# A change to a kernel

A Trainium2 kernel in raw Bass for eight cores. Each change is traced through the code before it is run; then its result is given, and at the end why.

## The inputs

The reference program's inputs, by name, type and shape, before any split over the cores:

~~~text
x: float32 [2, 128, 256]
ctx_1024: float32 [2, 2048, 128]
L0_xattn_Wq: float32 [256, 2048]
L0_xattn_Wk: float32 [128, 2048]
L0_xattn_Wv: float32 [128, 2048]
L0_xattn_Wo: float32 [2048, 256]
L0_xattn_gq: float32 [128]
L0_xattn_gk: float32 [128]
L0_attn_w_in: float32 [256, 768]
L0_attn_b_in: float32 [768]
L0_attn_w_out: float32 [256, 256]
L0_attn_b_out: float32 [256]
L0_ffn_w1: float32 [1024, 256]
L0_ffn_b1: float32 [1024]
L0_ffn_ln_g: float32 [1024]
L0_ffn_ln_b: float32 [1024]
L0_ffn_w2: float32 [256, 1024]
L0_ffn_b2: float32 [256]
L1_xattn_Wq: float32 [256, 256]
L1_xattn_bq: float32 [256]
L1_xattn_Wk: float32 [128, 256]
L1_xattn_bk: float32 [256]
L1_xattn_Wv: float32 [128, 256]
L1_xattn_bv: float32 [256]
L1_xattn_Wkv_dca: float32 [128, 512]
L1_xattn_bkv_dca: float32 [512]
L1_xattn_qn_w: float32 [16]
L1_xattn_qn_b: float32 [16]
L1_xattn_kn_w: float32 [16]
L1_xattn_kn_b: float32 [16]
L1_xattn_kn_dca_w: float32 [16]
L1_xattn_kn_dca_b: float32 [16]
L1_xattn_Wo: float32 [256, 256]
L1_xattn_bo: float32 [256]
L1_attn_qkv: float32 [256, 768]
L1_attn_o_proj: float32 [256, 256]
L1_attn_gamma: float32 [256]
L1_attn_beta: float32 [256]
L1_ffn_router_w: float32 [16, 256]
L1_ffn_expert_bias: float32 [16]
L1_ffn_gate_proj: float32 [16, 256, 224]
L1_ffn_up_proj: float32 [16, 256, 224]
L1_ffn_down_proj: float32 [16, 224, 256]
~~~

## The kernel

This version passes the check below. Parts that the changes do not touch are left out, as marked.

~~~python
from contextlib import ExitStack
import numpy as np
import concourse.bass as bass
from concourse import mybir
F32 = mybir.dt.float32
F32R = mybir.dt.float32r
BF16 = mybir.dt.bfloat16
ALU = mybir.AluOpType
ACT = mybir.ActivationFunctionType
AX = mybir.AxisListType
P = 128
EPS = 1e-5
def build(nc, a, out):
    B, S, D = a["x"].shape
    KV = a["ctx_1024"].shape[1]
    C = a["ctx_1024"].shape[2]
    H = 16
    HD0 = a["L0_xattn_gq"].shape[0]
    NC = KV // P
    KC = D // P
    G = 4
    NG = H // G
    R = out.shape[0]
    assert S == P and C == P and HD0 == P
    ctx = ExitStack()
    with ctx:
# ... lines 27 to 30 left out
        ps = ctx.enter_context(nc.psum_tensor("ps", [P, 8, 512], F32))
        ident = sb("ident", [P, P])
# ... lines 33 to 42 left out
        KB = 1024
# ... lines 44 to 47 left out
        def at(name, offset, shape, dt=F32):
            size = int(np.prod(shape[1:])) * mybir.dt.size(dt)
            assert offset + size <= ARENA
            return nc.alloc_sbuf_tensor_at(name, shape, dt, offset=base + int(offset))
# ... lines 52 to 68 left out
        gains = sb("gains", [P, 2])
# ... lines 70 to 89 left out
        HD = D // H
        QUAD_ROWS = 32
# ... lines 92 to 106 left out
        SA_VW = HD + 2
# ... lines 108 to 142 left out
        ff_stats = sb("ff_stats", [P, B, 2, 6])
        ff_mv = sb("ff_mv", [P, B, 2])
# ... lines 145 to 153 stand in the diff
        UNITS = H // QUAD * NC
        TILE = P // HD
        KBLOCKS = H // TILE * NC // 4
        TBLOCKS = NC // 4
# ... lines 158 to 161 left out
        VW = HD + 1
# ... lines 163 to 170 left out
        xb_rk = at("xb_rk", 104 * KB, [P, TBLOCKS, P])
        xb_rk_hi = at("xb_rk_hi", 100 * KB, [P, TBLOCKS, P], F32R)
        xb_rk_lo = at("xb_rk_lo", 102 * KB, [P, TBLOCKS, P], F32R)
        xb_sq = [at("xb_sq0", 96 * KB, [P, 4, 512]), at("xb_sq1", 88 * KB, [P, 4, 512])]
# ... lines 175 to 181 stand in the diff
        xb_vec = sb("xb_vec", [P, 6, HD])
        xb_gain = sb("xb_gain", [P, 2, HD])
# ... lines 184 to 186 left out
        xb_bd = at("xb_bd", 14 * KB, [P, 2 * D])
        xb_wo = at("xb_wo", 8 * KB, [P, KC, D])
# ... lines 189 to 198 stand in the diff
        xb_o = at("xb_o", 107 * KB, [P, D])
        xb_pdT = at("xb_pdT", 108 * KB, [P, KC, S])
        xb_qfT = at("xb_qfT", 109 * KB, [P, KC, S])
        xb_oh = at("xb_oh", 110 * KB, [P, H // QUAD * S])
        xb_kd = at("xb_kd", 100 * KB, [P, 2 * D])
        xb_kdm = at("xb_kdm", 62 * KB, [P, 2 * D])
        xb_kdT = at("xb_kdT", 40 * KB, [P, KC, P])
        xb_pd = at("xb_pd", 41 * KB, [P, D])
        xb_bkv = at("xb_bkv", 42 * KB, [P, 2 * D])
# ... lines 208 to 213 left out
        def quarter(ap, r):
            return ap.rearrange("p (g r n) -> p g r n", r=4, n=P)[:, :, r, :]
        def v_heads(c):
            return xb_v[:, c:c + 2, HD - 1:HD - 1 + H * VW].rearrange("p c (h d) -> p c h d", d=VW)[:, :, :, 0:HD]
        def heads(ap):
# ... lines 219 to 225 stand in the diff
        sb_g = at("sb_g", 10 * KB, [P, 2, D])
        sb_h = at("sb_h", 64 * KB, [P, D])
        sb_hT = at("sb_hT", 65 * KB, [P, KC, S])
        sb_wT = [at("sb_wqT", 106 * KB, [P, KC, D]), at("sb_wkT", 108 * KB, [P, KC, D]), at("sb_wvT", 62 * KB, [P, KC, D])]
        SB_BANKS = (3, 2, 3, 7, 3)
        sb_qk = at("sb_qk", 188 * KB, [P, KC, D])
        sb_vo = at("sb_vo", 190 * KB, [P, KC, D])
# ... lines 233 to 238 left out
        E = a["L1_ffn_router_w"].shape[0]
        TOP = 4
        EI = a["L1_ffn_gate_proj"].shape[2]
        IC = 2
# ... lines 243 to 252 stand in the diff
        mo_s = at("mo_s", 74 * KB, [R, E])
        mo_gt = at("mo_gt", 75 * KB, [R, E, E])
        mo_eq = at("mo_eq", 76 * KB, [R, E, E])
# ... lines 256 to 267 stand in the diff
            "ctx_rest_loaded": "DMA: its other chunks",
            "wk_loaded": "DMA: Wk of the first quarter of the heads",
            "wk2_loaded": "DMA: Wk of the second quarter",
            "wq_loaded": "DMA: Wq of the first half of the heads",
# ... lines 272 to 345 left out
            "ff_silu": "ACT: their silu",
            "ff_gelu": "ACT: their gelu",
            "ff_lnvar": "DVE: mean and variance of the inner layernorm",
            "ff_lnrstd": "Pool: its 1/deviation",
# ... lines 350 to 357 stand in the diff
            "xb_bk_done": "ACT: it in SBUF, the bank is read",
            "xb_k_psum": "TensorE: a block of centred k, transposed",
            "xb_k_sq": "ACT: its squares",
            "xb_k_kept": "ACT: the block with its bias in SBUF, its bank is read",
# ... lines 362 to 369 left out
            "xb_v_done": "ACT: them in SBUF, the bank is read",
            "xb_const": "Pool: the constants around v, then the order of the experts",
            "xb_q_psum": "TensorE: q, centred",
            "xb_q_sq": "ACT: its squares",
# ... lines 374 to 388 stand in the diff
            "xb_oT_psum": "TensorE: half of the heads transposed",
            "xb_oT_done": "DVE: them in SBUF",
            "xb_last_psum": "TensorE: the next step for the last rows, in the bank that holds no sums",
            "xb_last_copied": "DVE: that result (k and q one after the other) in SBUF",
# ... lines 393 to 396 left out
            "xb_pd_exp": "ACT: the exponentials of those",
            "xb_pd_done": "DVE: their probabilities",
            "xb_od_done": "DVE: their part of the heads with v's bias, bank 1 is read",
            "sb_w_loaded": "DMA: the single-headed attention's weights",
            "sb_w_psum": "TensorE: Wq, Wk or Wv of it transposed, then Wq times Wk transposed, then Wv times Wo",
            "sb_w_done": "ACT, for the last one DVE: that in SBUF, its bank is read",
            "sb_rstd_done": "Pool: the factor of its two norms",
            "sb_psum": "TensorE: its next product",
            "sb_act": "ACT: its next result",
            "sb_dve": "DVE: its next result",
            "mo_w_loaded": "DMA: the experts' gates and ups, five of the eight long ahead",
            "mo_down_loaded": "DMA: the experts' downs",
# ... lines 409 to 422 left out
        M = {name: sem(name) for name in semaphores}
        block = ctx.enter_context(nc.Block())
        @block.sync
        def _(sp):
            def load_context(first, last, loaded):
                sp.dma_start(ctx_nat[:, first:last, 0:C],
                             a["ctx_1024"][0].rearrange("(p c) d -> p c d", c=NC)[:, first:last, :]).then_inc(M[loaded], 16)
            half = H * HD0 // 2
            w_q = a["L0_xattn_Wq"].rearrange("(k p) n -> p k n", p=P)
            load_context(0, 4, "ctx_loaded")
            sp.dma_start(wk[:, 0:half // 2], a["L0_xattn_Wk"][:, 0:half // 2]).then_inc(M["wk_loaded"], 16)
            sp.dma_start(wk[:, half // 2:half], a["L0_xattn_Wk"][:, half // 2:half]).then_inc(M["wk2_loaded"], 16)
            sp.dma_start(x_sb[:, :, :], a["x"].rearrange("b s d -> s b d")).then_inc(M["x_loaded"], 16)
            sp.dma_start(wk[:, half:], a["L0_xattn_Wk"][:, half:]).then_inc(M["sa_w_loaded"], 16)
            load_context(4, NC, "ctx_rest_loaded")
            sp.dma_start(wq[:, :, 0:half], w_q[:, :, 0:half]).then_inc(M["wq_loaded"], 16)
            sp.dma_start(wq[:, :, half:], w_q[:, :, half:]).then_inc(M["wq2_loaded"], 16)
            sp.dma_start(causal[:, :], a["causal"]).then_inc(M["small_loaded"], 16)
            sp.dma_start(gains[:, 0:1], a["L0_xattn_gq"].rearrange("(p o) -> p o", o=1)).then_inc(M["small_loaded"], 16)
            sp.dma_start(gains[:, 1:2], a["L0_xattn_gk"].rearrange("(p o) -> p o", o=1)).then_inc(M["small_loaded"], 16)
# ... lines 443 to 447 left out
            def expert_weights(t, name, k):
                sp.dma_start(t[k][:, :, :, :].rearrange("p e k i -> p e (k i)"),
                             a[name][k * QUADS:(k + 1) * QUADS].rearrange("e (p k) i -> p e (k i)", k=KC)).then_inc(M["mo_w_loaded"], 16)
# ... lines 451 to 457 left out
            for j, name in enumerate(("qn_w", "qn_b", "kn_w", "kn_b", "kn_dca_w", "kn_dca_b")):
                sp.dma_start(xb_vec[:, j, :], a["L1_xattn_" + name].rearrange("(o n) -> o n", o=1).to_broadcast([P, HD])).then_inc(M["xb_wkv_loaded"], 16)
            sp.dma_start(xb_bq[:, :], a["L1_xattn_bq"].rearrange("(o n) -> o n", o=1).to_broadcast([P, D])).then_inc(M["xb_wkv_loaded"], 16)
            sp.dma_start(w_in[:, :, :], a["L0_attn_w_in"].rearrange("(k p) n -> p k n", p=P)).then_inc(M["sa_w_loaded"], 16)
            for j in range(KC):
                for q in range(P // QUAD_ROWS):
                    first = q % 2 * 2 * QUAD_ROWS + j * QUAD_ROWS
                    sp.dma_start(w_out[first:first + QUAD_ROWS, q // 2, :],
                                 a["L0_attn_w_out"][j * P + q * QUAD_ROWS:j * P + (q + 1) * QUAD_ROWS, :]).then_inc(M["sa_w_loaded"], 16)
# ... lines 467 to 477 left out
            for t, name in ((b1_all, "L0_ffn_b1"), (lng_all, "L0_ffn_ln_g"), (lnb_all, "L0_ffn_ln_b"), (b2_all, "L0_ffn_b2")):
                sp.dma_start(t[:, :], a[name].rearrange("(o n) -> o n", o=1).to_broadcast([P, a[name].shape[0]])).then_inc(M["ffb_loaded"], 16)
# ... lines 480 to 482 left out
            sp.dma_start_transpose(w2qT[:, :, :, :].rearrange("p o k n -> p (o k) n"), w2q[:, :, :].rearrange("p o i -> p (o i)")).then_inc(M["wqT_loaded"], 16)
# ... lines 484 to 506 stand in the diff
            sp.dma_start(xb_bd[:, :], a["L1_xattn_bkv_dca"].rearrange("(o n) -> o n", o=1).to_broadcast([P, 2 * D])).then_inc(last, 16)
            sp.dma_start(xb_wo[:, :, :], a["L1_xattn_Wo"].rearrange("(k p) n -> p k n", p=P)).then_inc(last, 16)
            sp.wait_ge(M["x_updated"], 3)
            sp.dma_start(xb_yd[:, :], a["ctx_1024"][0, KV - DCA:KV, :]).then_inc(last, 16)
            sp.dma_start(xb_wo_row[:, :], a["L1_xattn_bo"].rearrange("(o n) -> o n", o=1)).then_inc(last, 16)
            sp.dma_start(mo_bias[:, :], a["L1_ffn_expert_bias"].rearrange("(o n) -> o n", o=1).to_broadcast([P, E])).then_inc(M["mo_r_loaded"], 16)
# ... lines 513 to 531 stand in the diff
        @block.gpsimd
        def _(pool):
            links = [0]
            def chained(ins):
                links[0] += 1
                ins.then_inc(M["pool_chain"], 1)
                pool.wait_ge(M["pool_chain"], links[0])
# ... lines 539 to 547 left out
            for q in range(P // R):
                pool.tensor_copy(mo_sum[q * R:(q + 1) * R, :], ident[q * R:(q + 1) * R, q * R:(q + 1) * R]).then_inc(M["const_made"], 1)
# ... lines 550 to 578 left out
            for g in range(TBLOCKS):
                rows = head_rows[g * QUAD_ROWS:(g + 1) * QUAD_ROWS, :]
# ... lines 581 to 600 left out
                pool.tensor_tensor(quarter(xb_klo[b // 4][:, :], r), quarter(xb_k[b // 4][:, :], r), quarter(xb_khi[b // 4][:, :], r).bitcast(F32), ALU.subtract).then_inc(M["xb_k_low"], 1)
# ... lines 602 to 629 left out
        def _(act):
# ... lines 631 to 782 left out
            for b in range(B):
                act.wait_ge(M["ff_normed"], b + 1)
# ... lines 785 to 790 left out
            for b in range(B):
                for g in range(2):
                    act.wait_ge(M["ff_qT_psum"], 2 + 2 * b + g)
                    act.activation(ff_qT2[:, 4 * g:4 * g + 4, b * S:(b + 1) * S], ps[:, 4 + 2 * b + g, :], ACT.Copy).then_inc(M["ff_qT_done"], 1)
# ... lines 795 to 802 left out
            act.activation(xb_s32[:, 2, 0:H], xb_s32[:, 1, 0:H], ACT.Sqrt, scale=1.0 / HD, bias=eps2[:, 0:1]).then_inc(M["xb_q_sqrt"], 1)
# ... lines 804 to 817 stand in the diff
                    act.wait_ge(M["xb_pv_done"], m // 2 - PBUFS + 1)
                bank = SCORE_BANKS[m // 2 % 3]
                act.activation(xb_p[m // 2 % PBUFS][:, :, :], ps[:, bank:bank + 2, :], ACT.Exp, bias=xb_shift[:, 0:1]).then_inc(M["xb_p_done"], 1)
                if m == LAST_EXP:
                    act.wait_ge(M["xb_sd_centred"], 1)
                    act.activation(xb_pd[:, :], xb_pd[:, :], ACT.Exp, scale=SC).then_inc(M["xb_pd_exp"], 1)
            act.wait_ge(M["mo_psum"], 1)
            act.activation(mo_rT[:, :, :], ps[:, 2, 0:KC * E].rearrange("p (k e) -> p k e", k=KC), ACT.Copy).then_inc(M["mo_act"], 1)
            act.wait_ge(M["sb_psum"], 1)
            act.activation(sb_hT[:, :, :], ps[:, 0, 0:KC * S].rearrange("p (k s) -> p k s", k=KC), ACT.Copy).then_inc(M["sb_act"], 1)
            act.wait_ge(M["sb_psum"], 2)
            act.activation(sb_gT[:, :], ps[:, 1, 0:KC * R], ACT.Copy).then_inc(M["sb_act"], 1)
            act.wait_ge(M["sb_dve"], 2)
            act.activation(sb_s[:, :], sb_s[:, :], ACT.Exp, scale=float(D) ** -0.5, bias=sb_m[:, 1:2], accum_out=sb_m[:, 2:3]).then_inc(M["sb_act"], 1)
            act.wait_ge(M["sb_psum"], 4)
            act.activation(sb_pT[:, :], ps[:, 5, 0:R], ACT.Copy).then_inc(M["sb_act"], 1)
            act.wait_ge(M["sb_psum"], 5)
            act.activation(sb_oT[:, :, :], ps[:, 6, 0:KC * R].rearrange("p (k r) -> p k r", k=KC), ACT.Copy).then_inc(M["sb_act"], 1)
            act.wait_ge(M["xT_psum"], 4)
            act.activation(mo_xnT[:, :, :], ps[:, 0, 0:KC * R].rearrange("p (k r) -> p k r", k=KC), ACT.Copy).then_inc(M["mo_act"], 1)
            act.wait_ge(M["mo_centred"], 1)
            act.activation(mo_s[:, :], mo_s[:, :], ACT.Exp, accum_out=mo_m[:, 1:2]).then_inc(M["mo_act"], 1)
            def silu(k):
                act.wait_ge(M["mo_gu_psum"], k + 1)
                act.activation(mo_sg[:, k, :], ps[:, 3 + k, 0:EI], ACT.Silu).then_inc(M["mo_silu"], 1)
            def product_copy(k):
# ... lines 844 to 846 left out
                act.activation(mo_aT[:, k % 2, :, :], ps[0:IP, 1 - k % 2, 0:IC * P].rearrange("p (i n) -> p i n", i=IC), ACT.Copy).then_inc(M["mo_aT_done"], 1)
# ... lines 848 to 854 left out
        def _(dve):
            links = [0]
            def chained(ins):
                links[0] += 1
                ins.then_inc(M["dve_chain"], 1)
                dve.wait_ge(M["dve_chain"], links[0])
# ... lines 861 to 1097 left out
            for b in range(B):
                dve.wait_ge(M["ff_h_psum"], b + 1)
# ... lines 1100 to 1104 left out
            for b in range(B):
# ... lines 1106 to 1112 left out
                dve.scalar_tensor_tensor(out=ff_h2[:, b, :], in0=ff_h2[:, b, :], scalar=ff_rstd[:, b:b + 1], in1=lnb_all[:, :], op0=ALU.mult, op1=ALU.add).then_inc(M["ff_normed"], 1)
            dve.wait_ge(M["ff_normed"], B)
# ... lines 1115 to 1123 left out
            vec = lambda t, j, n=H: t[:, j, :].unsqueeze(1).to_broadcast([P, n, HD])
            dve.wait_ge(M["xb_q_sq"], 1)
            dve.tensor_reduce(xb_s32[:, 1, 0:H], heads(xb_t[:, :]), AX.X, ALU.add).then_inc(M["xb_q_ss"], 1)
            dve.wait_ge(M["xb_q_sqrt"], 1)
# ... lines 1128 to 1148 stand in the diff
            def last_rows(stage):
                if stage == 0:
                    dve.wait_ge(M["xb_last_psum"], 1)
                    dve.tensor_copy(xb_ydT[:, :, :], ps[:, 1, 0:DCA].unsqueeze(1).to_broadcast([P, 8, DCA])).then_inc(M["xb_last_copied"], 1)
                elif stage == 1:
                    dve.wait_ge(M["xb_last_psum"], 2)
                    chained(dve.tensor_tensor(xb_kd[:, :], ps[:, 1, :], xb_bd[:, :], ALU.add))
                    k, k2 = xb_kd[:, 0:D], xb_qk[:, :]
                    head_means(xb_d32[:, 0, :], heads(k), H)
                    chained(dve.tensor_tensor(heads(k), heads(k), per_head(xb_d32[:, 0, :], H), ALU.subtract))
                    chained(dve.tensor_tensor(k2, k, k, ALU.mult))
                    dve.tensor_reduce(xb_d32[:, 1, :], heads(k2), AX.X, ALU.add).then_inc(M["xb_kd_ss"], 1)
                elif stage == 5:
                    dve.wait_ge(M["xb_kd_rstd"], 1)
                    k = heads(xb_kd[:, 0:D])
                    chained(dve.tensor_tensor(k, k, per_head(xb_d32[:, 3, :], H), ALU.mult))
                    chained(dve.tensor_tensor(k, k, vec(xb_vec, 4), ALU.mult))
                    chained(dve.tensor_tensor(k, k, vec(xb_vec, 5), ALU.add))
                    dve.tensor_tensor(xb_kdm[:, :].rearrange("p (v h d) -> p v h d", h=8, d=HD), xb_kd[:, :].rearrange("p (v h d) -> p v h d", h=8, d=HD),
# ... lines 1168 to 1178 stand in the diff
                    dve.wait_ge(M["xb_pd_exp"], 1)
                    chained(dve.tensor_reduce(xb_d32[:, 1, :], pd, AX.X, ALU.add))
                    chained(dve.reciprocal(xb_d32[:, 2, :], xb_d32[:, 1, :]))
# ... lines 1182 to 1199 stand in the diff
            def joined(kc):
                r = slice(kc * P, (kc + 1) * P)
                dve.wait_ge(M["xb_od_done"], 1)
# ... lines 1203 to 1225 stand in the diff
                dve.wait_ge(M["y_psum"], 3 * B + b + 1)
                dve.tensor_tensor(x_sb[:, b, :], x_sb[:, b, :], ps[:, 3 + b, 0:D], ALU.add).then_inc(M["x_updated"], 1)
# ... lines 1228 to 1246 left out
            dve.wait_ge(M["mo_r_loaded"], 32)
# ... lines 1248 to 1250 left out
            dve.tensor_scalar(mo_s[:, :], mo_s[:, :], mo_m[:, 0:1], None, ALU.subtract).then_inc(M["mo_centred"], 1)
# ... lines 1252 to 1255 left out
            other = mo_s[:, :].unsqueeze(1).to_broadcast([R, E, E])
# ... lines 1257 to 1277 left out
        def _(pe):
# ... lines 1279 to 1342 left out
            def warm_up(n, bank=7):
                for _ in range(n):
                    pe.matmul(ps[:, bank, :], warm[:, :], warm[:, :].unsqueeze(1).to_broadcast([P, 4, P]), start=True, stop=True)
            def scores(i):
# ... lines 1347 to 1356 left out
                for t in range(2):
                    c = b * NC + 2 * c2 + t
                    bank = score_bank(i) + t
# ... lines 1360 to 1396 left out
            def weighted_sums(i):
# ... lines 1398 to 1404 left out
                for t in range(2):
                    c = b * NC + 2 * c2 + t
                    for h in range(G):
                        at = ps[:, 4 + 2 * (j % 2) + h // 2, (h % 2) * (C + 2):(h % 2) * (C + 2) + C + 1]
                        first = c2 == 0 and t == 0
# ... lines 1410 to 1489 left out
            def v_block(u):
# ... lines 1491 to 1494 left out
                for c in (2 * u, 2 * u + 1):
                    dst = ps[:, u % 2, c % 2 * D:(c % 2 + 1) * D]
# ... lines 1497 to 1515 left out
            for j in range(KC):
                pe.wait_ge(M["sa_qkT"], j + 1)
                pe.wait_ge(M["sa_km_done"], j + 1)
                for q in range(4):
                    rows = slice(q * QUAD_ROWS, (q + 1) * QUAD_ROWS)
# ... lines 1521 to 1535 left out
            for g in range(4):
                pe.wait_ge(M["sa_pT_done"], g + 1)
                for t in range(4):
                    first = (8 * (t // 2) + 2 * g + t % 2) * SA_VW
# ... lines 1540 to 1611 left out
            pe.wait_ge(M["sb_w_done"], 2)
# ... lines 1613 to 1617 left out
            pe.wait_ge(M["xb_k_norm"], KBLOCKS)
# ... lines 1619 to 1624 left out
            pe.wait_ge(M["sb_w_done"], 3)
# ... lines 1626 to 1629 left out
            last.then_inc(M["xb_q_psum"], 1)
# ... lines 1631 to 1686 stand in the diff
                    last = pe.matmul(ps[:, 1, :], xb_ydT[:, :, :].rearrange("p r k -> p (r k)"), xb_wd[:, :], start=True, stop=True)
# ... lines 1688 to 1739 stand in the diff
            output_part(1).then_inc(M["y_psum"], 1)
            pe.wait_ge(M["mo_r_loaded"], 32)
# ... lines 1742 to 1762 left out
            pe.transpose(ps[:, 5, 0:R], sb_s[:, :], ident[0:R, 0:R]).then_inc(M["sb_psum"], 1)
# ... lines 1764 to 1821 left out
def kernel(**inputs):
# ... lines 1823 to 1826 left out
    B, S, D = x.shape
    share = CORES // B
    rows = S // share
    nc = bacc.Bacc("TRN2", target_bir_lowering=False, num_devices=CORES)
    in_maps = []
    for core in range(CORES):
        b, first = core // share, core % share * rows
# ... lines 1834 to 1844 left out
~~~

## The check

Each version is built for the chip and then run in the instruction-level simulator with its race detector on. The run must end, and the outputs must be finite and agree with the reference within bounds. A version can fail by a data race, a semaphore race, a deadlock, NaN or inf, wrong values, a read of memory that it has not written, or a refusal by the build. The simulator fills memory that was never written with NaN and refuses most reads of bytes that still belong to an earlier tile.

## Change 1, to the kernel above

~~~diff
--- before.py
+++ after.py
@@ -145,9 +145,7 @@
         ff_rstd = sb("ff_rstd", [P, B])
         DCA = 16
         assert DCA == NC and B == 1
-        PAIRS = H // 2
         W = 3 * HD
-        PW = 2 * W
         EPS2 = 1e-6
         SC = float(HD) ** -0.5
         QUAD = 4
@@ -175,7 +173,6 @@
         xb_khi = [at("xb_khi0", 64 * KB, [P, NC * P], F32R), at("xb_khi1", 32 * KB, [P, NC * P], F32R)]
         xb_k = [at("xb_k0", 72 * KB, [P, NC * P]), at("xb_k1", 112 * KB, [P, NC * P])]
         xb_klo = [at("xb_klo0", 72 * KB, [P, NC * P], F32R), at("xb_klo1", 112 * KB, [P, NC * P], F32R)]
-        xb_kT = [at(f"xb_kT{n}", o * KB, [PW, NC * P], F32R) for n, o in enumerate((156, 164, 172, 180, 24, 64, 72, 88))]
         xb_v = at("xb_v", 44 * KB, [P, NC, HD + H * VW])
         xb_wq = at("xb_wq", 24 * KB, [P, KC, D])
         xb_bq = sb("xb_bq", [P, D])
@@ -189,10 +186,9 @@
         xb_wo_row = at("xb_wo_row", 103 * KB, [1, D])
         xb_p = [at(f"xb_p{i}", o * KB, [P, 2, QUAD * S]) for i, o in enumerate((0, 4, 96))]
         PBUFS = len(xb_p)
-        xb_qT2 = at("xb_qT2", 80 * KB, [PW, PAIRS, 2 * S], F32R)
+        xb_qhi = at("xb_qhi", 80 * KB, [P, 2, 2, S], F32R)
+        xb_qlo = at("xb_qlo", 82 * KB, [P, 2, 2, S], F32R)
         pair_mask = sb("pair_mask", [P, 2])
-        QT_BANKS = ((6, 0, 2), (7, 2, 4), (2, 4, 8))
-        xb_qn = at("xb_qn", 98 * KB, [P, PAIRS, 3, 2 * HD], F32R)
         xb_q = at("xb_q", 104 * KB, [P, D])
         xb_t = at("xb_t", 105 * KB, [P, D])
         xb_qk = at("xb_qk", 106 * KB, [P, D])
@@ -219,7 +215,8 @@
             return ap.rearrange("p (h d) -> p h d", d=HD)
         SCORE_BANKS = (4, 6, 2)
         BATCH = 4
-        LAST_BATCHES = {8: 0, 12: 1, 28: 6, 32: 8, 40: 11, 44: 12}
+        LAST_BATCHES = {8: 0, 12: 1, 24: 6, 28: 8, 44: 11, 48: 12}
+        HALF_UNITS = UNITS // 2
         LAST_EXP = 36
         sb_w = at("sb_w", 16 * KB, [P, KC, 3 * D])
         sb_wo = at("sb_wo", 22 * KB, [P, KC, D])
@@ -243,10 +240,10 @@
         IP = EI // IC
         QUADS = P // R
         GROUPS = E // QUADS
-        mo_gate = [at(f"mo_gate{k}", o * KB, [P, QUADS, KC, EI]) for k, o in enumerate((120, 134, 148, 33))]
-        mo_up = [at(f"mo_up{k}", o * KB, [P, QUADS, KC, EI]) for k, o in enumerate((127, 141, 112, 16))]
+        mo_gate = [at(f"mo_gate{k}", o * KB, [P, QUADS, KC, EI]) for k, o in enumerate((120, 134, 148, 88))]
+        mo_up = [at(f"mo_up{k}", o * KB, [P, QUADS, KC, EI]) for k, o in enumerate((127, 141, 24, 16))]
         mo_down = at("mo_down", 156 * KB, [IP, E, IC, D])
-        mo_r = at("mo_r", 119 * KB, [E, D])
+        mo_r = at("mo_r", 31 * KB, [E, D])
         mo_bias = at("mo_bias", 102.75 * KB, [P, E])
         mo_first = at("mo_first", 155 * KB, [P, E, E])
         mo_rT = at("mo_rT", 72 * KB, [P, KC, E])
@@ -256,12 +253,12 @@
         mo_rank = at("mo_rank", 77 * KB, [R, E])
         mo_sg = at("mo_sg", 78 * KB, [P, GROUPS, EI])
         mo_a = at("mo_a", 82 * KB, [P, GROUPS, EI])
-        mo_aT = at("mo_aT", 24 * KB, [IP, 2, IC, P])
-        mo_y = at("mo_y", 26 * KB, [P, D])
+        mo_aT = at("mo_aT", 67 * KB, [IP, 2, IC, P])
+        mo_y = at("mo_y", 70.5 * KB, [P, D])
         mo_m = sb("mo_m", [R, 3])
         mo_w = sb("mo_w", [P, GROUPS])
         mo_sum = sb("mo_sum", [P, R])
-        mo_xnT = at("mo_xnT", 27 * KB, [P, KC, R])
+        mo_xnT = at("mo_xnT", 71.5 * KB, [P, KC, R])
         semaphores = {
             "x_loaded": "DMA: x",
             "ctx_loaded": "DMA: the context's first four chunks",
@@ -350,8 +347,6 @@
             "ff_normed": "DVE: a sequence through the inner layernorm",
             "xb_wkv_loaded": "DMA: the second cross attention's weights of k and v, its gains and q's bias, then its weights of q",
             "xb_d_loaded": "DMA: the last rows, their weights, the output's and the biases of k and v everywhere",
-            "xb_kT0_loaded": "DMA: the first eight heads' k in stacked rows",
-            "xb_kT1_loaded": "DMA: the other heads' k in stacked rows",
             "xb_w_split": "DVE: the weights of k (centred) and v in high and low parts, then k's bias centred",
             "xb_q_ready": "DVE: q's gains times k's and the shift of the scores, then Wq and bq centred",
             "xb_bk_psum": "TensorE: k's bias in a column",
@@ -374,15 +369,13 @@
             "xb_q_ss": "DVE: their sums",
             "xb_q_sqrt": "ACT: the deviations",
             "xb_q_done": "DVE: q with its gains, for the last rows",
-            "xb_qk_high": "DVE: high part of q times k's gains",
-            "xb_qk_high2": "ACT: that part once more",
-            "xb_qk_low": "DVE: its low part",
-            "xb_qT_psum": "TensorE: pairs of heads of the stacked q transposed, in banks 6, 7 and 2",
-            "xb_qT_upper": "ACT: the first heads of those pairs in SBUF, by bank 6, 7, 2",
-            "xb_qT_lower": "DVE: their second heads in SBUF, by bank 7, 6, 2",
-            "xb_s_psum": "TensorE: two units' scores",
+            "xb_qk_done": "DVE: q times k's gains",
+            "xb_qT_psum": "TensorE: it transposed, eight heads in a bank's quarter",
+            "xb_qT_high": "DVE: eight heads' high part, even and odd heads apart",
+            "xb_qT_low": "DVE: their low part",
+            "xb_s_psum": "TensorE: four heads' scores with two chunks",
             "xb_p_done": "ACT: their exponentials, the banks are read",
-            "xb_pv_done": "TensorE: the units' sums, xb_p is read",
+            "xb_pv_done": "TensorE: their sums, xb_p is read",
             "xb_oh_done": "DVE: four heads' sums in SBUF, the bank is read",
             "xb_ohT_psum": "TensorE: them transposed",
             "xb_o_done": "DVE: four heads divided (their bank is read), or half of the heads added to the last rows' part",
@@ -484,23 +477,17 @@
             sp.wait_ge(M["y_psum"], 2)
             sp.dma_start(sb_w[:, :, :], a["L1_attn_qkv"].rearrange("(k p) n -> p k n", p=P)).then_inc(M["sb_w_loaded"], 16)
             sp.dma_start(sb_wo[:, :, :], a["L1_attn_o_proj"].rearrange("(k p) n -> p k n", p=P)).then_inc(M["sb_w_loaded"], 16)
-            def stack_keys(t, loaded):
-                def quadrant(j, part, n):
-                    sp.dma_start(xb_kT[t * TILE // 2 + n][j * QUAD_ROWS:(j + 1) * QUAD_ROWS, :].bitcast(F32),
-                                 part[n * QUAD_ROWS:(n + 1) * QUAD_ROWS, :].bitcast(F32)).then_inc(loaded, 16)
-                sp.wait_ge(M["xb_k_high"], (t + 1) * TBLOCKS)
-                for j, n in ((0, 0), (2, 1), (0, 1), (2, 0), (0, 2), (2, 3), (0, 3), (2, 2)):
-                    if t == 0 and n == 2 and j == 0:
-                        sp.wait_ge(M["ff_normed"], B)
-                    quadrant(j, xb_khi[t], n)
-                sp.wait_ge(M["xb_k_low"], (t + 1) * TBLOCKS)
-                for n in (2, 0, 3, 1):
-                    quadrant(1, xb_klo[t], n)
             sp.wait_ge(M["ff_h_done"], 1)
             last = M["xb_d_loaded"]
             for j, name in enumerate(("L1_xattn_bk", "L1_xattn_bv")):
                 sp.dma_start(xb_bkv[:, j * D:(j + 1) * D], a[name].rearrange("(o n) -> o n", o=1).to_broadcast([P, D])).then_inc(last, 16)
-            stack_keys(0, M["xb_kT0_loaded"])
+            def down_weights(first, last):
+                for e in range(first, last, 4):
+                    sp.dma_start(mo_down[:, e:e + 4, :, :].rearrange("p e i n -> p e (i n)"),
+                                 a["L1_ffn_down_proj"][e:e + 4].rearrange("e (p i) n -> p e (i n)", i=IC)).then_inc(M["mo_down_loaded"], 16)
+            sp.wait_ge(M["ff_normed"], B)
+            sp.wait_ge(M["ff_h_psum"], 1)
+            down_weights(0, E // 2)
             sp.wait_ge(M["xb_v_psum"], VBLOCKS)
             sp.wait_ge(M["xb_k_psum"], KBLOCKS)
             sp.dma_start(xb_wd[:, :], a["L1_xattn_Wkv_dca"]).then_inc(last, 16)
@@ -513,19 +500,14 @@
             sp.wait_ge(M["sb_w_psum"], 1)
             for j, name in enumerate(("L1_attn_gamma", "L1_attn_beta")):
                 sp.dma_start(sb_g[:, j, :], a[name].rearrange("(o n) -> o n", o=1).to_broadcast([P, D])).then_inc(M["sb_w_loaded"], 16)
-            sp.wait_ge(M["xb_kT0_loaded"], 12 * 16)
             sp.wait_ge(M["xb_q_psum"], 1)
-            stack_keys(1, M["xb_kT1_loaded"])
             sp.wait_ge(M["sb_w_psum"], 5)
             expert_weights(mo_up, "L1_ffn_up_proj", 3)
-            sp.wait_ge(M["xb_kT1_loaded"], 12 * 16)
-            sp.dma_start(mo_r[:, :], a["L1_ffn_router_w"]).then_inc(M["mo_r_loaded"], 16)
             expert_weights(mo_up, "L1_ffn_up_proj", 2)
             expert_weights(mo_gate, "L1_ffn_gate_proj", 3)
-            sp.wait_ge(M["xb_s_psum"], UNITS // 4)
-            for e in range(0, E, 4):
-                sp.dma_start(mo_down[:, e:e + 4, :, :].rearrange("p e i n -> p e (i n)"),
-                             a["L1_ffn_down_proj"][e:e + 4].rearrange("e (p i) n -> p e (i n)", i=IC)).then_inc(M["mo_down_loaded"], 16)
+            sp.dma_start(mo_r[:, :], a["L1_ffn_router_w"]).then_inc(M["mo_r_loaded"], 16)
+            sp.wait_ge(M["xb_s_psum"], HALF_UNITS // 2)
+            down_weights(E // 2, E)
             sp.wait_ge(M["x_updated"], 6 * B)
             sp.dma_start(out, x_sb[0:R, 0, :]).then_inc(M["out_done"], 16)
             sp.wait_ge(M["out_done"], 16)
@@ -804,14 +786,6 @@
             act.activation(xb_den[:, 0:1], eps2[:, 0:1], ACT.Exp)
             single_head_copy(3)
             act.wait_ge(M["xb_q_ready"], 1)
-            act.wait_ge(M["xb_qk_high"], 1)
-            act.activation(xb_qn[:, :, 1, :], xb_qn[:, :, 0, :].bitcast(F32), ACT.Copy).then_inc(M["xb_qk_high2"], 1)
-            for g, (bank, first, last) in enumerate(QT_BANKS):
-                act.wait_ge(M["xb_qT_psum"], g + 1)
-                if g == 1:
-                    act.wait_ge(M["xb_qT_lower"], 1)
-                act.activation(xb_qT2[:, first:last, 0:S], ps[0:PW, bank, 0:(last - first) * S].rearrange("p (n s) -> p n s", s=S), ACT.Copy,
-                               scale=pair_mask[0:PW, 0:1]).then_inc(M["xb_qT_upper"], 1)
             for m in range(0, UNITS, 2):
                 act.wait_ge(M["xb_s_psum"], m // 2 + 1)
                 if m // 2 >= PBUFS:
@@ -1128,21 +1102,21 @@
             chained(dve.reciprocal(xb_s32[:, 3, 0:H], xb_s32[:, 2, 0:H]))
             chained(dve.tensor_tensor(heads(xb_q[:, :]), heads(ps[:, 1, 0:D]), per_head(xb_s32[:, 3, 0:H], H), ALU.mult))
             chained(dve.tensor_tensor(heads(xb_qk[:, :]), heads(xb_q[:, :]), vec(xb_gain, 0), ALU.mult))
-            chained(dve.tensor_tensor(heads(xb_qk[:, :]), heads(xb_qk[:, :]), vec(xb_gain, 1), ALU.add))
-            by_pair = xb_qk[:, :].rearrange("p (n i) -> p n i", i=2 * HD)
-            dve.tensor_copy(xb_qn[:, :, 0, :], by_pair).then_inc(M["xb_qk_high"], 1)
-            dve.wait_ge(M["xb_qk_high"], 1)
-            dve.tensor_tensor(xb_qn[:, :, 2, :], by_pair, xb_qn[:, :, 0, :].bitcast(F32), ALU.subtract).then_inc(M["xb_qk_low"], 1)
+            dve.tensor_tensor(heads(xb_qk[:, :]), heads(xb_qk[:, :]), vec(xb_gain, 1), ALU.add).then_inc(M["xb_qk_done"], 1)
+            def queries(t):
+                q = ps[:, 1, t * S:(t + 1) * S]
+                dve.tensor_tensor(xb_qhi[:, t, :, :], q.unsqueeze(1).to_broadcast([P, 2, S]), pair_mask[:, :].unsqueeze(2).to_broadcast([P, 2, S]),
+                                  ALU.mult).then_inc(M["xb_qT_high"], 1)
+                dve.wait_ge(M["xb_qT_high"], t + 1)
+                for i in range(2):
+                    last = dve.scalar_tensor_tensor(out=xb_qlo[:, t, i, :], in0=q, scalar=pair_mask[:, i:i + 1], in1=xb_qhi[:, t, i, :].bitcast(F32),
+                                                    op0=ALU.mult, op1=ALU.subtract)
+                last.then_inc(M["xb_qT_low"], 1)
+            dve.wait_ge(M["xb_qT_psum"], 1)
+            queries(0)
             dve.wait_ge(M["sb_w_psum"], 5)
             dve.tensor_copy(sb_vo[:, :, :], ps[:, SB_BANKS[4], :].rearrange("p (k d) -> p k d", k=KC)).then_inc(M["sb_w_done"], 1)
-            for g in (1, 0, 2):
-                bank, first, last = QT_BANKS[g]
-                if g == 1:
-                    dve.wait_ge(M["xb_qT_psum"], 2)
-                else:
-                    dve.wait_ge(M["xb_qT_upper"], g + 1)
-                dve.tensor_scalar(xb_qT2[:, first:last, S:2 * S], ps[0:PW, bank, 0:(last - first) * S].rearrange("p (n s) -> p n s", s=S),
-                                  pair_mask[0:PW, 1:2], None, ALU.mult).then_inc(M["xb_qT_lower"], 1)
+            queries(1)
             chained(dve.tensor_tensor(heads(xb_q[:, :]), heads(xb_q[:, :]), vec(xb_vec, 0), ALU.mult))
             dve.tensor_tensor(heads(xb_q[:, :]), heads(xb_q[:, :]), vec(xb_vec, 1), ALU.add).then_inc(M["xb_q_done"], 1)
             pd = heads(xb_pd[:, :])
@@ -1168,11 +1142,11 @@
                                       head_mask[:, :].unsqueeze(1).unsqueeze(3).to_broadcast([P, 4, 8, HD]), ALU.mult).then_inc(M["xb_kdm_done"], 1)
                 elif stage == 6:
                     dve.wait_ge(M["xb_last_psum"], 3)
-                    for dst, half in ((xb_kdT, ps[:, 0, 0:D]), (xb_qfT, ps[:, 0, D:2 * D])):
+                    for dst, half in ((xb_kdT, ps[:, 1, 0:D]), (xb_qfT, ps[:, 1, D:2 * D])):
                         dve.tensor_copy(dst[:, :, :], half.rearrange("p (k s) -> p k s", k=KC)).then_inc(M["xb_last_copied"], 1)
                 elif stage == 8:
                     dve.wait_ge(M["xb_last_psum"], 4)
-                    sd = ps[:, 0, 0:D].rearrange("p (h k) -> p h k", k=DCA)
+                    sd = ps[:, 1, 0:D].rearrange("p (h k) -> p h k", k=DCA)
                     chained(dve.tensor_reduce(xb_d32[:, 0, :], sd, AX.X, ALU.max))
                     dve.tensor_tensor(pd, sd, per_head(xb_d32[:, 0, :], H), ALU.subtract).then_inc(M["xb_sd_centred"], 1)
                 elif stage == 10:
@@ -1182,18 +1156,18 @@
                     dve.tensor_tensor(pd, pd, per_head(xb_d32[:, 2, :], H), ALU.mult).then_inc(M["xb_pd_done"], 1)
                 elif stage == 11:
                     dve.wait_ge(M["xb_last_psum"], 5)
-                    dve.tensor_copy(xb_pdT[:, :, :], ps[:, 1, 0:D].rearrange("p (k s) -> p k s", k=KC)).then_inc(M["xb_last_copied"], 1)
+                    dve.tensor_copy(xb_pdT[:, :, :], ps[:, 0, 0:D].rearrange("p (k s) -> p k s", k=KC)).then_inc(M["xb_last_copied"], 1)
                 elif stage == 12:
                     dve.wait_ge(M["xb_last_psum"], 6)
                     dve.wait_ge(M["xb_d_loaded"], 7 * 16)
-                    dve.tensor_tensor(heads(xb_o[:, :]), heads(ps[:, 1, 0:D]), xb_bkv[:, :].rearrange("p (h v d) -> p h v d", v=2, d=HD)[:, :, 1, :],
+                    dve.tensor_tensor(heads(xb_o[:, :]), heads(ps[:, 0, 0:D]), xb_bkv[:, :].rearrange("p (h v d) -> p h v d", v=2, d=HD)[:, :, 1, :],
                                       ALU.add).then_inc(M["xb_od_done"], 1)
-            def sums_copy(n):
-                dve.wait_ge(M["xb_pv_done"], (n + 1) * NC // 2)
-                dve.tensor_copy(xb_oh[:, n * S:(n + 1) * S], ps[:, n % 2, n * S:(n + 1) * S]).then_inc(M["xb_oh_done"], 1)
+            def sums_copy(t):
+                dve.wait_ge(M["xb_pv_done"], (t + 1) * HALF_UNITS // 2)
+                dve.tensor_copy(xb_oh[:, t * 2 * S:(t + 1) * 2 * S], ps[:, t, 0:2 * S]).then_inc(M["xb_oh_done"], 1)
             def outputs(n):
-                dve.wait_ge(M["xb_ohT_psum"], n + 1)
-                o = ps[:, n % 2, n * S:(n + 1) * S].rearrange("p (h d) -> p h d", h=QUAD)
+                dve.wait_ge(M["xb_ohT_psum"], n // 2 + 1)
+                o = ps[:, n // 2, n % 2 * S:(n % 2 + 1) * S].rearrange("p (h d) -> p h d", h=QUAD)
                 chained(dve.reciprocal(xb_den[:, n * QUAD:(n + 1) * QUAD], o[:, :, 2 * HD - 1]))
                 dve.tensor_tensor(heads(xb_t[:, n * QUAD * HD:(n + 1) * QUAD * HD]), o[:, :, HD - 1:2 * HD - 1],
                                   per_head(xb_den[:, n * QUAD:(n + 1) * QUAD], QUAD), ALU.mult).then_inc(M["xb_o_done"], 1)
@@ -1203,23 +1177,17 @@
                 dve.wait_ge(M["xb_o_done"], (2, 5)[kc])
                 dve.tensor_tensor(xb_o[:, r], xb_o[:, r], xb_t[:, r], ALU.add).then_inc(M["xb_o_done"], 1)
                 dve.wait_ge(M["xb_oT_psum"], kc + 1)
-                dve.tensor_copy(xb_qfT[:, kc, :], ps[:, 1, kc * S:(kc + 1) * S]).then_inc(M["xb_oT_done"], 1)
-            last_rows(0)
-            last_rows(1)
+                dve.tensor_copy(xb_qfT[:, kc, :], ps[:, kc, kc * S:(kc + 1) * S]).then_inc(M["xb_oT_done"], 1)
+            for stage in (0, 1, 5, 6, 8):
+                last_rows(stage)
             sums_copy(0)
-            last_rows(5)
             outputs(0)
-            last_rows(6)
-            last_rows(8)
+            outputs(1)
+            for stage in (10, 11, 12):
+                last_rows(stage)
+            joined(0)
             sums_copy(1)
-            last_rows(10)
-            outputs(1)
-            last_rows(11)
-            last_rows(12)
-            joined(0)
-            sums_copy(2)
             outputs(2)
-            sums_copy(3)
             outputs(3)
             joined(1)
             for b in range(B):
@@ -1631,56 +1599,66 @@
             single_head_product(1)
             pe.wait_ge(M["x_updated"], 3)
             pe.wait_ge(M["xb_k_norm"], KBLOCKS)
-            warm_up(9, QT_BANKS[0][0])
-            pe.wait_ge(M["xb_qk_high2"], 1)
-            pe.wait_ge(M["xb_qk_low"], 1)
-            for bank, first, last in QT_BANKS:
-                for j in range(first, last):
-                    done = pe.transpose(ps[0:PW, bank, (j - first) * S:(j - first + 1) * S], xb_qn[:, j, :, :].bitcast(F32).rearrange("p b i -> p (b i)"), ident[:, :])
-                done.then_inc(M["xb_qT_psum"], 1)
-            def scores_t(m):
-                n, c = m // NC, m % NC
-                if m == 0:
-                    pe.wait_ge(M["xb_kT0_loaded"], 12 * 16)
+            warm_up(5, 6)
+            pe.wait_ge(M["xb_qk_done"], 1)
+            for t in range(2):
+                last = pe.transpose(ps[:, 1, t * S:(t + 1) * S], xb_qk[:, t * P:(t + 1) * P], ident[:, :])
+            last.then_inc(M["xb_qT_psum"], 1)
+            def scores_t(b):
+                t, first = b // (NC // 2), b % (NC // 2) * 2
+                if b == 0:
+                    pe.wait_ge(M["xb_k_high"], TBLOCKS)
+                    pe.wait_ge(M["xb_k_low"], TBLOCKS)
                     pe.wait_ge(M["sb_w_done"], 4)
-                    warm_up(3, 4)
-                if m == UNITS // 2:
-                    pe.wait_ge(M["xb_kT1_loaded"], 12 * 16)
-                if m == 0 or m == 2:
-                    pe.wait_ge(M["xb_qT_upper"], m // 2 + 1)
-                    pe.wait_ge(M["xb_qT_lower"], 2)
-                if m == 4:
-                    pe.wait_ge(M["xb_qT_upper"], 3)
-                    pe.wait_ge(M["xb_qT_lower"], 3)
+                    warm_up(2, 4)
+                    pe.wait_ge(M["xb_qT_high"], 1)
+                if b == 1:
                     pe.wait_ge(M["sb_w_done"], 5)
-                if m >= 6 and m % 2 == 0:
-                    pe.wait_ge(M["xb_p_done"], m // 2 - 2)
-                for t in range(2):
-                    last = pe.matmul(ps[:, SCORE_BANKS[m // 2 % 3] + m % 2, t * 2 * S:(t + 1) * 2 * S], xb_kT[2 * n + t][:, c * P:(c + 1) * P], xb_qT2[:, 2 * n + t, :],
-                                     start=True, stop=True)
-                if m % 2 == 1:
-                    last.then_inc(M["xb_s_psum"], 1)
-            def head_sums(m):
-                n, c = m // NC, m % NC
-                if m == 0:
+                if b == NC // 2:
+                    pe.wait_ge(M["xb_k_high"], KBLOCKS)
+                    pe.wait_ge(M["xb_k_low"], KBLOCKS)
+                    pe.wait_ge(M["xb_qT_low"], 2)
+                if b >= 1:
+                    pe.wait_ge(M["xb_p_done"], 2 * b - 1)
+                for c in (first, first + 1):
+                    for k, q in ((xb_khi, xb_qhi), (xb_klo, xb_qhi), (xb_khi, xb_qlo)):
+                        if b == 0 and c == 0 and q is xb_qlo:
+                            pe.wait_ge(M["xb_qT_low"], 1)
+                        for j in range(4):
+                            rows = slice(j * QUAD_ROWS, (j + 1) * QUAD_ROWS)
+                            bank = SCORE_BANKS[(2 * b + j // 2) % 3] + j % 2
+                            last = pe.matmul(ps[:, bank, c % 2 * 2 * S:(c % 2 + 1) * 2 * S], k[t][rows, c * P:(c + 1) * P], q[rows, t, :, :],
+                                             start=(k is xb_khi and q is xb_qhi), stop=(q is xb_qlo), skip_group_check=True)
+                            if c == first + 1 and q is xb_qlo and j % 2 == 1:
+                                last.then_inc(M["xb_s_psum"], 1)
+            def head_sums(b):
+                t, first = b // (NC // 2), b % (NC // 2) * 2
+                if b == 0:
                     pe.wait_ge(M["xb_const"], 2)
-                if m % 2 == 0:
-                    pe.wait_ge(M["xb_p_done"], m // 2 + 1)
-                if m == NC:
-                    pe.wait_ge(M["xb_kd_ss"], 1)
-                elif m == 2 * NC:
+                elif first == 0:
                     pe.wait_ge(M["xb_sd_centred"], 1)
-                elif m == 3 * NC:
-                    pe.wait_ge(M["xb_oT_done"], 1)
-                for q in range(QUAD):
-                    h = n * QUAD + q
-                    last = pe.matmul(ps[32 * q:32 * q + 32, n % 2, n * S:(n + 1) * S], xb_v[0:P - 1, c, h * VW:h * VW + 2 * HD],
-                                     xb_p[m // 2 % PBUFS][0:P - 1, m % 2, q * S:(q + 1) * S], start=(c == 0), stop=(c == NC - 1), skip_group_check=True)
-                if m % 2 == 1:
-                    last.then_inc(M["xb_pv_done"], 1)
+                def chunk(i, c):
+                    for q in range(QUAD):
+                        h = (2 * t + i) * QUAD + q
+                        last = pe.matmul(ps[32 * q:32 * q + 32, t, i * S:(i + 1) * S], xb_v[0:P - 1, c, h * VW:h * VW + 2 * HD],
+                                         xb_p[(2 * b + i) % PBUFS][0:P - 1, q // 2, (c % 2 * 2 + q % 2) * S:(c % 2 * 2 + q % 2 + 1) * S],
+                                         start=(c == 0 and i == 0), stop=(c == NC - 1), skip_group_check=True)
+                    if c == first + 1:
+                        last.then_inc(M["xb_pv_done"], 1)
+                if first == 0:
+                    pe.wait_ge(M["xb_p_done"], 2 * b + 2)
+                    for c in (0, 1):
+                        chunk(0, c)
+                        chunk(1, c)
+                else:
+                    for i in range(2):
+                        pe.wait_ge(M["xb_p_done"], 2 * b + 1 + i)
+                        chunk(i, first)
+                        chunk(i, first + 1)
             def last_rows(stage):
                 if stage == 0:
                     pe.wait_ge(M["xb_d_loaded"], 7 * 16)
+                    pe.wait_ge(M["xb_qT_low"], 2)
                     last = pe.transpose(ps[:, 1, 0:DCA], xb_yd[:, :], ident[0:DCA, 0:DCA])
                 elif stage == 1:
                     pe.wait_ge(M["xb_last_copied"], 1)
@@ -1688,52 +1666,51 @@
                 elif stage == 6:
                     pe.wait_ge(M["xb_kdm_done"], 1)
                     pe.wait_ge(M["xb_q_done"], 1)
-                    pe.wait_ge(M["xb_o_done"], 1)
                     for kc in range(KC):
-                        pe.transpose(ps[:, 0, kc * P:(kc + 1) * P], xb_kdm[:, kc * P:(kc + 1) * P], ident[:, :])
+                        pe.transpose(ps[:, 1, kc * P:(kc + 1) * P], xb_kdm[:, kc * P:(kc + 1) * P], ident[:, :])
                     for kc in range(KC):
-                        last = pe.transpose(ps[:, 0, D + kc * S:D + (kc + 1) * S], xb_q[:, kc * P:(kc + 1) * P], ident[:, :])
+                        last = pe.transpose(ps[:, 1, D + kc * S:D + (kc + 1) * S], xb_q[:, kc * P:(kc + 1) * P], ident[:, :])
                 elif stage == 8:
                     pe.wait_ge(M["xb_last_copied"], 3)
                     for kc in range(KC):
-                        last = pe.matmul(ps[:, 0, kc * P:(kc + 1) * P], xb_qfT[:, kc, :], xb_kdT[:, kc, :], start=True, stop=True)
+                        last = pe.matmul(ps[:, 1, kc * P:(kc + 1) * P], xb_qfT[:, kc, :], xb_kdT[:, kc, :], start=True, stop=True)
                 elif stage == 11:
                     pe.wait_ge(M["xb_pd_done"], 1)
                     pe.wait_ge(M["xb_o_done"], 2)
                     for kc in range(KC):
-                        last = pe.transpose(ps[:, 1, kc * S:(kc + 1) * S], xb_pd[:, kc * P:(kc + 1) * P], ident[:, :])
+                        last = pe.transpose(ps[:, 0, kc * S:(kc + 1) * S], xb_pd[:, kc * P:(kc + 1) * P], ident[:, :])
                 elif stage == 12:
                     pe.wait_ge(M["xb_last_copied"], 4)
                     for kc in range(KC):
-                        last = pe.matmul(ps[:, 1, kc * P:(kc + 1) * P], xb_pdT[:, kc, :], xb_kdm[:, D + kc * P:D + (kc + 1) * P], start=True, stop=True)
+                        last = pe.matmul(ps[:, 0, kc * P:(kc + 1) * P], xb_pdT[:, kc, :], xb_kdm[:, D + kc * P:D + (kc + 1) * P], start=True, stop=True)
                 else:
                     return
                 last.then_inc(M["xb_last_psum"], 1)
-            def sums_transpose(n):
-                pe.wait_ge(M["xb_oh_done"], n + 1)
-                pe.transpose(ps[:, n % 2, n * S:(n + 1) * S], xb_oh[:, n * S:(n + 1) * S], ident[:, :]).then_inc(M["xb_ohT_psum"], 1)
+            def sums_transpose(t):
+                pe.wait_ge(M["xb_oh_done"], t + 1)
+                for n in (2 * t, 2 * t + 1):
+                    last = pe.transpose(ps[:, t, n % 2 * S:(n % 2 + 1) * S], xb_oh[:, n * S:(n + 1) * S], ident[:, :])
+                last.then_inc(M["xb_ohT_psum"], 1)
             def output_transpose(kc):
                 pe.wait_ge(M["xb_o_done"], (3, 6)[kc])
-                pe.transpose(ps[:, 1, kc * S:(kc + 1) * S], xb_o[:, kc * P:(kc + 1) * P], ident[:, :]).then_inc(M["xb_oT_psum"], 1)
+                pe.transpose(ps[:, kc, kc * S:(kc + 1) * S], xb_o[:, kc * P:(kc + 1) * P], ident[:, :]).then_inc(M["xb_oT_psum"], 1)
             def output_part(kc):
                 pe.wait_ge(M["xb_oT_done"], kc + 1)
                 return pe.matmul(ps[:, 3, 0:D], xb_qfT[:, kc, :], xb_wo[:, kc, :], start=False, stop=(kc == KC - 1))
             for first in range(0, UNITS, BATCH):
-                for m in range(first, first + BATCH):
-                    scores_t(m)
+                scores_t(first // BATCH)
                 if first in LAST_BATCHES:
                     last_rows(LAST_BATCHES[first])
-                elif first > NC and first % NC == BATCH:
-                    sums_transpose(first // NC - 1)
-                elif first == 3 * NC:
+                elif first == HALF_UNITS + 2 * BATCH:
+                    sums_transpose(0)
+                elif first == UNITS - 2 * BATCH:
                     output_transpose(0)
-                for m in range(max(first - BATCH, 0), first):
-                    head_sums(m)
+                if first > 0:
+                    head_sums(first // BATCH - 1)
             pe.matmul(ps[:, 3, 0:D], ones[0:1, :], xb_wo_row[:, :], start=True, stop=False)
             output_part(0)
-            for m in range(UNITS - BATCH, UNITS):
-                head_sums(m)
-            sums_transpose(3)
+            head_sums(UNITS // BATCH - 1)
+            sums_transpose(1)
             hold_clock(5, 3)
             output_transpose(1)
             hold_clock(5, 2)
~~~

### Trace

**Step 1. The hunks in order.**
- Constants: `PAIRS` and `PW` go.
- Buffers: `xb_kT` (eight stacked key tiles) goes. `xb_qT2`, `xb_qn` and `QT_BANKS` go; `xb_qhi` (80 KB) and `xb_qlo` (82 KB) arrive.
- `LAST_BATCHES` is renumbered; `HALF_UNITS` is new.
- `mo_gate[3]` moves 33→88, `mo_up[2]` 112→24, `mo_r` 119→31, `mo_aT` to 67, `mo_y` to 70.5, `mo_xnT` to 71.5 KB.
- Semaphores: the `xb_kT*` and `xb_qk_*` names go; `xb_qk_done`, `xb_qT_high` and `xb_qT_low` arrive.
- Sync: `stack_keys` goes; `mo_down` loads in two halves.
- ACT: the q copies go.
- DVE: `queries(t)`; the last rows change banks; sums are copied per half.
- TensorE: `scores_t(b)` in four row tiles, `head_sums(b)` over two chunks, new transposes.

**Step 2. Sizes.** `HD=16`, `D=256`, `KC=2`, `NC=16`, `UNITS=64`, `HALF_UNITS=32`, so 16 batches and 32 exponentials. `xb_khi`/`xb_klo` lie at 64–72, 72–80, 32–40 and 112–120 KB. Each q array is 2·2·128·4 = 2 KB, so 80–84 KB, inside the bytes of the old `xb_qT2`.

**Step 3. Do moved expert tensors overwrite keys that are now read in place?** An expert tile fits the 7 KB spacing. `mo_up[2]` is 24–31, `mo_r` 31–32, `mo_gate[3]` 88–95; none meets the key ranges. `xb_wq` (24–26) is read before `xb_q_psum`, which the sync queue awaits. `xb_sq1` (88–96) belongs to the norm of k; TensorE waits `xb_k_norm >= KBLOCKS` before it issues the product raising `xb_q_psum`. These loads also follow `sb_w_psum >= 5`. `mo_aT`, `mo_y` and `mo_xnT` lie in `xb_khi[0]`, last read at batch 7; ACT writes `mo_aT` and `mo_xnT` after its exponential loop, and `mo_y` belongs to that late phase. These printed overlaps close.

**Step 4. The early half of `mo_down`.** Eight experts take 16 KB, 156–172. The waits before it are `ff_h_done`, `ff_normed` and `ff_h_psum`; the old wait on `xb_k_high` went. The earlier tenants there are in lines left out, so no finding rests on this. The second half (172–188) waits `xb_s_psum >= 16`, far later. Four DMAs in total still increment `mo_down_loaded`, and `mo_r_loaded` still reaches 32.

**Step 5. q.** `xb_qk_done` releases two transposes into bank 1, whose old q was read by a chained DVE operation earlier. `queries(0)` reads columns 0–127, writes the masked high part, waits `xb_qT_high >= 1`, and then subtracts it; `queries(1)` waits 2. Each operation has one PSUM tensor and otherwise SBUF operands. Does `last.then_inc` cover i=0? The Trainium skill's PSUM page gives VectorE a strict FIFO queue, and i=1 finishes behind i=0. For q, `pair_mask` is now used on all 128 rows instead of 96; its writer is left out. The old stack had two 16-row heads per 32-row quadrant, so its pattern by quadrant suits the new layout.

**Step 6. Score banks.** For b=0, j=0..3 writes banks 4,5,6,7; for b=1, 2,3,4,5; for b=15, 4,5,6,7. Do row tiles share a bank while open? No: within a batch `(2*b + j // 2) % 3` plus `j % 2` gives four distinct banks, which answers the row-tile rule on the PSUM page there. The operands are 32-row slices at 0/32/64/96. In one bank, chunk `first` closes its three products before chunk `first+1` starts, so the second clear hits no open sum.

**Step 7. Bank reuse.** Batch b reuses the banks of exponentials 2b−3 and 2b−2; `xb_p_done >= 2*b - 1` covers both. For b=1 that is 1, covering banks 4 and 5, and banks 2 and 3 stand behind `sb_w_done >= 5`. For b=8 the wait is 15, and the second half of k is awaited through `KBLOCKS`. `xb_s_psum` rises at j=1 and j=3, after both matmuls of a bank pair; MATMULs complete in program order.

**Step 8. Layout into the sums.** A score column is `c%2*256` plus 128 for an odd head; `head_sums` reads bank `q // 2` and column block `c%2*2 + q%2`. Head `(2t+i)*4+q` agrees with row tile `2i+q//2`. The buffer `(2b+i)%3` agrees with exponential `2b+i`.

**Step 9. Sum accumulation.** At c=0, i=0 starts each column tile's quadrant; i=1 then finds cleared bits and overwrites. Chunks run (0,0),(1,0),(0,1),(1,1). Nothing starts again until the half ends.

**Step 10. Can the loop lock?** Exponential k waits `xb_pv_done >= k-2`. For k=17 that is 15, from `head_sums(7)`, issued in the iteration of batch 8. `head_sums(8)` waits `xb_p_done >= 18` after `scores_t(9)`; exponentials 16 and 17 have their scores. ACT at m=36 waits `xb_sd_centred`, whose TensorE stage 8 was issued at batch 7. No cycle follows.

**Step 11. Last rows.** Stage 0 at batch 2 waits `xb_qT_low >= 2`, so bank 1 has been read. Stage 1 waits copy 1; stage 6 waits `xb_kdm_done`, behind stage 1's read; stage 8 waits 3 copies. `head_sums(8)` then takes bank 1 after `xb_sd_centred`. Bank 0: `sums_copy(0)` waits 16; batch 10 transposes after `xb_oh_done >= 1`; stage 11 at batch 11 waits `xb_o_done >= 2`; stage 12 waits copy 4. DVE's order 0,1,5,6,8, copy, outputs, 10,11,12, join matches. The batch-14 transpose waits `xb_o_done >= 3`, which follows the read of stage 12.

**Step 12. The end.** The bias product writes bank 3, last read by exponential 29. `scores_t(15)` only waits 29, which leaves a question; `head_sums(14)` waits 30 before that product, so it closes. The second half follows counts 32, `xb_oh_done` 2, `xb_o_done` 5 then 6, in bank 1.

**Step 13. Weighing.** No printed line yields a failure. The riskiest new access is row tiles writing score banks being read out, closed by `pe.wait_ge(M["xb_p_done"], 2 * b - 1)`. The residue is the hidden former tenants of 156–172 KB and the hidden mask writer. A pass is forecast.

Verdict before the run: it passes the check (chance of passing: 78 in 100).

### Result

The version failed with a semaphore race.

~~~text
SemaphoreRace: DVE (I-1685) increments semaphore 232:sb_w_done from 4 to 5 and is not ordered after PE (I-3215)'s wait for it >= 4, which can be met by Activation (I-1002) (incremented it to 4) and also by this update: on hardware the wait may pass after either.
~~~

## Trying a fix

The message says that DVE (I-1685) raises sb_w_done from 4 to 5 unordered with PE (I-3215)'s wait >= 4, which Activation (I-1002) should meet. In scores_t, b == 0 waits sb_w_done >= 4 before warm_up(2, 4) and scores into banks 4 to 7; SB_BANKS[3] is 7, which single_head_copy(3) reads. DVE copies sb_vo after only sb_w_psum >= 5. With ACT's copy late, DVE's increment can make 3 into 4 and PE passes early. The change removed TensorE's wait on xb_qk_high2, which ACT raised after single_head_copy(3) and which likely kept the later wait harmless. A repair can order DVE's increment after ACT's four, or after PE's wait. A DVE wait for 4 does the former directly. The other printed counts that TensorE awaits partway come from one engine each, so no second place needs it.

~~~diff
--- before.py
+++ after.py
@@ -1116,4 +1116,5 @@
             queries(0)
             dve.wait_ge(M["sb_w_psum"], 5)
+            dve.wait_ge(M["sb_w_done"], 4)
             dve.tensor_copy(sb_vo[:, :, :], ps[:, SB_BANKS[4], :].rearrange("p (k d) -> p k d", k=KC)).then_inc(M["sb_w_done"], 1)
             queries(1)
~~~

DVE's increment to 5 now follows the four increments from ACT, so PE's wait for 4 can be met only by ACT and its wait for 5 only by DVE. Totals and space stay the same. ACT issues single_head_copy(3) before it needs xb_q_ready or scores, so the new wait should close no cycle. The remaining risk is a second fault hidden by the first, chiefly in the early half of mo_down at 156 to 172 KB, whose earlier tenants are left out. Chance of passing: 77 in 100.

The patched version passed the check.

The run confirms that ordering DVE's increment after ACT's four clears the race; the patched version was not run on a chip. The wait cures the fault without undoing a hunk. It gives up a possible overlap of DVE's `sb_vo` copy, and of `queries(1)` behind it, with ACT's last `sb_w` copy. The first try's "one engine each" is partly a guess: the lines that raise `xb_k_high` are left out.

## Why change 1 failed

The detector's rule decides: an increment that a wait did not count is safe when it is ordered after the wait, or after the increments that the wait counted. A total that comes out right does not help an intermediate threshold.

Before the change, TensorE's wait on `xb_qk_high2` had put ACT's fourth copy in the past before the wait for 4 was reached, so DVE's increment could not let TensorE pass ahead of that copy. Its replacement, `xb_qk_done`, comes from DVE and says nothing of that copy.

A chip could be harmed (not run): TensorE could write bank 7 during ACT's read, which the Trainium skill's PSUM page calls a collision with wrong data.

The trace in hindsight. No step examined `pe.wait_ge(M["sb_w_done"], 4)`. Step 1 noted "ACT: the q copies go", but no later step listed the waits removed with them, `pe.wait_ge(M["xb_qk_high2"], 1)` among them. Step 7 came closest: "banks 2 and 3 stand behind `sb_w_done >= 5`". That count is sound, since 5 needs every increment. The lower threshold, which two engines can fill, was left untested, as was bank 7's earlier reader.

The printed code was enough to raise the doubt, although the body of `single_head_copy` is left out. The description `"ACT, for the last one DVE: that in SBUF, its bank is read"` gives the two producers, and the diff shows the handshake go while the waits for 4 and 5 stay. The patched version supplies the missing order on DVE's side.

Step 13's "No printed line yields a failure" was therefore false. Its claim that the `xb_p_done` wait closes the writes to the score banks can hold only from batch 1, since that wait stands under `if b >= 1`; at batch 0 bank 7 depended on the wait for 4.

To carry over. When a change removes a handshake between two engines, check each remaining wait on a semaphore that several engines increment: an intermediate count may have relied on that handshake to show whose increment had already arrived.
